# A change to a kernel

A Trainium2 kernel in Tile. Each change is traced through the code before it is run; then its result is given, and at the end why.

## The inputs

From the reference program:

~~~python
kernel_name = 'mk_sandwich_d2_jaxref_r8_be8f3e'
~~~

The reference program's inputs, by name, type and shape:

~~~text
L0_attn_x: float32 [4, 1024, 128]
L0_attn_Wqkv: float32 [384, 128]
L0_attn_Wout: float32 [128, 128]
L0_ffn_w_ln1: float32 [128]
L0_ffn_Wq: float32 [128, 1024]
L0_ffn_Wkva: float32 [128, 48]
L0_ffn_Wkvb: float32 [16, 512]
L0_ffn_Wo: float32 [1024, 128]
L0_ffn_w_ln2: float32 [128]
L0_ffn_Wgate: float32 [128, 8]
L0_ffn_expert_bias: float32 [8]
L0_ffn_Wg: float32 [8, 128, 64]
L0_ffn_Wu: float32 [8, 128, 64]
L0_ffn_Wd: float32 [8, 64, 128]
L0_ffn_sWg: float32 [1, 128, 64]
L0_ffn_sWu: float32 [1, 128, 64]
L0_ffn_sWd: float32 [1, 64, 128]
L1_attn_w_qkv: float32 [128, 384]
L1_ffn_U1: float32 [128, 32]
L1_ffn_V1: float32 [32, 512]
L1_ffn_b1: float32 [512]
L1_ffn_U2: float32 [512, 32]
L1_ffn_V2: float32 [32, 128]
L1_ffn_b2: float32 [128]
~~~

## The kernel

This version passes the check below. Parts that the changes do not touch are left out, as marked.

~~~python
import math
from collections import deque
from contextlib import ExitStack
import concourse.bass as bass
import concourse.tile as tile
from concourse import mybir
from concourse._compat import with_exitstack
from concourse.masks import make_identity
F32 = mybir.dt.float32
AF = mybir.ActivationFunctionType
ALU = mybir.AluOpType
AX = mybir.AxisListType
PSUM = bass.MemoryType.PSUM
P = 128
B, T, D = 4, 1024, 128
NT = T // P
H = 16
NG = 4
DK = 8
EPS = 1e-5
E, I = 8, 64
R = 16
NEG = -1e30
LEAST = -3e38
LIGHT, SPARE, RING = range(3)
class Task:
    def __init__(self, gen, pieces=0):
        self.gen = gen
        self.left = pieces
        self.done = False
        self.kind = None
        self.ready = 0
    def look(self, step=0):
        if self.kind is None and not self.done:
            self.piece(step)
        return self.kind
    def piece(self, step=0):
        before, said = self.kind, next(self.gen, None)
        if before is not None:
            self.left = max(0, self.left - 1)
        if said is None:
            self.done = True
            return
        self.kind, wait = said if isinstance(said, tuple) else (said, 1 if before else 0)
        self.ready = step + wait
    def finish(self):
        while not self.done:
            self.piece()
def free_size(x):
    n = 1
    for d in x.shape[1:]:
        n *= d
    return n
class Metered:
    def __init__(self, engine, name, owed):
        self.engine, self.name, self.owed = engine, name, owed
    def __getattr__(self, op):
        call = getattr(self.engine, op)
        if not callable(call):
            return call
        def counted(*args, **kw):
            if self.name == "PE":
                moving = args[1] if op == "transpose" else kw["rhs"]
                weights = args[1] if op == "transpose" else kw["lhsT"]
                rows, cols = (-(-n // 32) / 4 for n in (weights.shape[0], free_size(weights)))
                n = 128 if op == "transpose" else 2 * free_size(moving)
                self.owed["PE"] += 0.833 * n * rows * cols
            elif self.name in self.owed:
                n = max(free_size(x) for x in (*args, *kw.values()) if hasattr(x, "shape"))
                self.owed[self.name] += 190 + n * (0.82 if self.name == "ACT" else 0.45 if op == "tensor_scalar" else 1.04)
            return call(*args, **kw)
        return counted
class MeteredCore:
    def __init__(self, nc):
        self.owed = {"PE": 0.0, "ACT": 0.0, "DVE": 0.0}
        self.tensor = Metered(nc.tensor, "PE", self.owed)
        self.scalar = Metered(nc.scalar, "ACT", self.owed)
        self.vector = Metered(nc.vector, "DVE", self.owed)
        self.gpsimd, self.sync = nc.gpsimd, nc.sync
    def pass_step(self):
        gone, self.owed["PE"] = self.owed["PE"], 0.0
        for e in ("ACT", "DVE"):
            self.owed[e] = min(max(0.0, self.owed[e] - gone - 400), 3000.0)
    def behind(self):
        return max(self.owed["ACT"], self.owed["DVE"]) - self.owed["PE"]
@with_exitstack
def sandwich(ctx: ExitStack, tc: tile.TileContext, a: dict, out: bass.AP):
    nc = MeteredCore(tc.nc)
    ET = mybir.EngineType
    ctx.enter_context(tc.manual_schedule(engines={ET.PE, ET.Activation, ET.DVE, ET.Pool, ET.SP}))
    const = ctx.enter_context(tc.tile_pool(name="const", bufs=1))
    pool1 = ctx.enter_context(tc.tile_pool(name="pool1", bufs=1))
    pool2 = ctx.enter_context(tc.tile_pool(name="pool2", bufs=2))
    pool3 = ctx.enter_context(tc.tile_pool(name="pool3", bufs=3))
    pool4 = ctx.enter_context(tc.tile_pool(name="pool4", bufs=4))
    pool6 = ctx.enter_context(tc.tile_pool(name="pool6", bufs=6))
    ps_s = ctx.enter_context(tc.tile_pool(name="ps_s", bufs=3, space=PSUM))
    ps_av = ctx.enter_context(tc.tile_pool(name="ps_av", bufs=1, space=PSUM))
    ps_m = ctx.enter_context(tc.tile_pool(name="ps_m", bufs=1, space=PSUM))
    def ctile(shape, name):
        return const.tile(shape, F32, tag=name, name=name)
    def load(shape, src, name):
        t = ctile(shape, name)
        nc.sync.dma_start(out=t, in_=src)
        return t
    def mtile(name):
        return ps_m.tile([P, 512], F32, tag="m", name=name)
    def rtile(name):
        return ps_s.tile([P, 2, 512], F32, tag="s", name=name)
    xs = []
    for b in range(B):
        xb = ctile([P, NT, D], f"x{b}")
        xs.append(xb)
        if b == 0:
            nc.sync.dma_start(out=xb, in_=a["L0_attn_x"][b].rearrange("(n p) d -> p n d", p=P))
    wqkv_n = pool2.tile([P, 4, D], F32, tag="ta", name="wqkv_n")
    nc.scalar.dma_start(out=wqkv_n[:, 0:3], in_=a["L0_attn_Wqkv"].rearrange("(s p) d -> p s d", p=P))
    nc.scalar.dma_start(out=wqkv_n[:, 3], in_=a["L0_attn_Wout"])
    for b in range(1, B):
        nc.sync.dma_start(out=xs[b], in_=a["L0_attn_x"][b].rearrange("(n p) d -> p n d", p=P))
    col = lambda v: v.rearrange("(p o) -> p o", o=1)
    stage = pool1.tile([P, 5 * 512], F32, tag="h", name="stage")
    wq = stage[:, 0 : H * 64]
    wkvb = stage[0:R, 1024 : 1024 + H * 32]
    wo_n = stage[:, 1536:2048].rearrange("p (g e) -> p g e", g=NG)
    w3_n = stage[:, 2048 : 2048 + 3 * D]
    nc.sync.dma_start(out=wq, in_=a["L0_ffn_Wq"])
    nc.sync.dma_start(out=wkvb, in_=a["L0_ffn_Wkvb"])
    wo_v = a["L0_ffn_Wo"].rearrange("(g j r) e -> j r g e", g=NG, j=4)
    for j in range(4):
        nc.sync.dma_start(out=wo_n[32 * j : 32 * j + 32], in_=wo_v[j, 0:32])
    nc.sync.dma_start(out=w3_n, in_=a["L1_attn_w_qkv"])
    wkva = load([P, 48], a["L0_ffn_Wkva"], "wkva")
    wln1 = load([P, 1], col(a["L0_ffn_w_ln1"]), "wln1")
    wln2 = load([P, 1], col(a["L0_ffn_w_ln2"]), "wln2")
    cos, sin = ctile([P, T], "cos"), ctile([P, T], "sin")
    for j in range(4):
        nc.sync.dma_start(out=cos[32 * j : 32 * j + 32], in_=a["rope_cos"][32:64])
        nc.sync.dma_start(out=sin[32 * j : 32 * j + 32], in_=a["rope_sin"][32:64])
    wgate = load([P, E], a["L0_ffn_Wgate"], "wgate")
    ebias = load([P, E], a["L0_ffn_expert_bias"].partition_broadcast(P), "ebias")
    wg = load([P, E, I], a["L0_ffn_Wg"].rearrange("e c i -> c e i"), "wg")
    wu = load([P, E, I], a["L0_ffn_Wu"].rearrange("e c i -> c e i"), "wu")
    wd = load([P, E // 2, D], a["L0_ffn_Wd"].rearrange("(q w) i c -> (w i) q c", w=2), "wd")
    swg = load([P, I], a["L0_ffn_sWg"][0], "swg")
    swu = load([P, I], a["L0_ffn_sWu"][0], "swu")
    swd = load([I, D], a["L0_ffn_sWd"][0], "swd")
    u1, v1 = ctile([P, 2, 32], "u1"), ctile([64, 512], "v1")
    for k in range(2):
        nc.sync.dma_start(out=u1[:, k], in_=a["L1_ffn_U1"])
        nc.sync.dma_start(out=v1[32 * k : 32 * k + 32], in_=a["L1_ffn_V1"])
    b1 = load([P, 4], a["L1_ffn_b1"].rearrange("(f p) -> p f", p=P), "b1")
    u2 = load([P, 4, 32], a["L1_ffn_U2"].rearrange("(f p) r -> p f r", p=P), "u2")
    v2 = ctile([P, D], "v2")
# ... lines 155 to 173 left out
    for s in range(4):
        nc.tensor.transpose(psw[:, s * P : (s + 1) * P], wqkv_n[:, s, :], ident)
    nc.scalar.copy(w1.rearrange("p s e -> p (s e)"), psw)
    cmask = ctile([P, P], "cmask")
# ... lines 178 to 188 left out
    def clear(t):
        nc.gpsimd.memset(t, 0.0)
        nc.gpsimd.tensor_tensor(t[:, 1], t[:, 1], one_row.to_broadcast([P, T]), ALU.add)
    clear(strips[0])
    vs = [ctile([P, NT, H * (DK + 1) + 32 - DK - 1], f"vals{i}") for i in range(2)]
    def by_head(v, t):
        return v[:, t, 0 : H * (DK + 1)].rearrange("p t (h d) -> p t h d", h=H)
    def ones_behind(v):
        nc.gpsimd.memset(v, 0.0)
        for t in range(2):
            nc.gpsimd.memset(by_head(v, slice(4 * t, 4 * t + 4))[:, :, :, DK : DK + 1], 1.0)
    def prepare_weights():
# ... lines 201 to 223 left out
        blocks = pool1.tile([P, NG, 4, R], F32, tag="attT", name="blocks")
        nc.gpsimd.memset(blocks, 0.0)
        psw = mtile("psw")
        for g in range(NG):
            nc.tensor.transpose(psw[:, R * g : R * g + R], wkvb[:, P * g : P * g + P], ident[0:R, 0:R])
        for j in range(4):
            rows = slice(32 * j, 32 * j + 32)
            nc.vector.tensor_copy(blocks[rows, :, j, :], psw[rows, 0 : NG * R].rearrange("p (g c) -> p g c", g=NG))
        yield SPARE
        wqn_T = pool1.tile([P, NG, P], F32, tag="y1", name="wqn_T")
        wqn = pool2.tile([P, NG, P], F32, tag="ta", name="wqn")
# ... lines 235 to 237 left out
        for g in range(NG):
            nc.tensor.transpose(psw[:, g * P : (g + 1) * P], wqn[:, g], ident)
        nc.vector.tensor_copy(wqn_T.rearrange("p g x -> p (g x)"), psw)
        yield SPARE
        nc.gpsimd.tensor_copy(w2r, wq_h[:, :, 32:64])
        psw = mtile("psw")
        for g in range(NG):
            nc.tensor.matmul(
                psw[:, 64 * g : 64 * g + 64], lhsT=wqn_T[:, g, :], rhs=blocks[:, g].rearrange("p j c -> p (j c)"),
                start=True, stop=True,
# ... lines 248 to 251 left out
        for g in range(NG):
            nc.tensor.matmul(
                psw[64 * (g % 2) : 64 * (g % 2) + 64, (g // 2) * P : (g // 2 + 1) * P],
                lhsT=blocks[:, g].rearrange("p j c -> p (j c)"), rhs=wo_n[:, g, :], start=True, stop=True,
# ... lines 256 to 263 left out
        nc.gpsimd.tensor_copy(w3.rearrange("p s e -> p (s e)"), w3_n)
        nc.vector.tensor_scalar(swd, swd, 0.5, None, ALU.mult)
        nc.vector.tensor_scalar(u2, u2, 0.5, None, ALU.mult)
    def stats(src, mv, ts=range(NT)):
        for i in ts:
            yield LIGHT, 0 if i > ts[0] else 1
            st = pool3.tile([P, 6], F32, tag="st", name="st")
            nc.vector.bn_stats(st, src[:, i, :])
            nc.vector.bn_aggr(mv[:, i, :], st)
    def new_stats():
        return pool4.tile([P, NT, 2], F32, tag="mv", name="mv")
    def inv_root(v, tag="rs", ts=range(NT)):
        rs = pool4.tile([P, NT], F32, tag=tag, name="rs")
        t = slice(ts[0], ts[-1] + 1)
        nc.vector.tensor_scalar(rs[:, t], v[:, t], EPS, None, ALU.add)
        nc.gpsimd.tensor_tensor(rs[:, t], rs[:, t], minus_half[:, t], ALU.pow)
        return rs
    def scaled(dst, src, rs, mean=None, on_act=True, ts=range(NT)):
        for i in ts:
            yield LIGHT, 0 if i > ts[0] else 2
            if i == ts[0] and mean is not None and on_act:
                nb = pool4.tile([P, NT], F32, tag="nb", name="nb")
                t = slice(ts[0], ts[-1] + 1)
                nc.vector.scalar_tensor_tensor(nb[:, t], mean[:, t], -1.0, rs[:, t], ALU.mult, ALU.mult)
            o, x, r = dst[:, i, :], src[:, i, :], rs[:, i : i + 1]
            if not on_act:
                nc.vector.tensor_scalar(o, x, mean[:, i : i + 1], r, ALU.subtract, ALU.mult)
            elif mean is None:
                nc.scalar.activation(o, x, AF.Copy, scale=r)
            else:
                nc.scalar.activation(o, x, AF.Identity, bias=nb[:, i : i + 1], scale=r)
    def normed(dst, src, on_act=True, ts=range(NT)):
        mv = new_stats()
        yield from stats(src, mv, ts)
        rs = inv_root(mv[:, :, 1], ts=ts)
        yield from scaled(dst, src, rs, mv[:, :, 0], on_act, ts)
    def add_normed(b, y, on_act=True, cs=range(2), tag="xm"):
        yield LIGHT
        t = pool1.tile([P, NT, D], F32, tag=tag, name="ynorm")
        yield from normed(t, y, on_act, range(4 * cs[0], 4 * cs[-1] + 4))
        for c in cs:
            yield LIGHT
            half = slice(4 * c, 4 * c + 4)
            nc.gpsimd.tensor_tensor(xs[b][:, half], xs[b][:, half], t[:, half], ALU.add)
    def transposed(dst, srcs, weight=None):
        ps = rtile("ps_t")
        for i, src in enumerate(srcs):
            nc.tensor.transpose(ps[:, i // 4, (i % 4) * P : (i % 4 + 1) * P], src, ident)
        flat = ps.rearrange("p c x -> p (c x)")[:, 0 : P * len(srcs)]
        if weight is None:
            nc.scalar.copy(dst, flat)
        else:
            nc.scalar.activation(dst, flat, AF.Copy, scale=weight)
    def tiles(t):
        return [t[:, i, :] for i in range(NT)]
    def new_xT(name, tag="xT"):
        return pool2.tile([P, T], F32, tag=tag, name=name)
    def normed_transposed(b, xT, tag, on_act=True):
        yield LIGHT
        xn = pool1.tile([P, NT, D], F32, tag=tag, name="xn")
        yield from normed(xn, xs[b], on_act)
        yield RING, 1
        transposed(xT, tiles(xn))
    def product(w, xT, name):
        ps = rtile(name)
        n = w.shape[1]
        for c in range(2):
            nc.tensor.matmul(ps[0:n, c, :], lhsT=w, rhs=xT[:, 512 * c : 512 * c + 512], start=True, stop=True)
        return ps[0:n].rearrange("p c x -> p (c x)")
    def project(packed, w, xT, copy):
        yield RING, 1
        t = pool2.tile([P, T], F32, tag=f"packed{len(packed)}", name="packed")
        packed.append(t)
        copy(t, product(w, xT, "ps_p"))
    def spread8(n, packed, g):
        t = strips[n % 3]
        for half, src in enumerate(packed):
            for j in range(4):
                nc.sync.dma_start(
                    out=t[32 * j : 32 * j + DK, half, :], in_=src[32 * g + DK * j : 32 * g + DK * j + DK, :]
                )
        return t
    def values8(v, xT, w, copy):
        yield RING
        ps = rtile("ps_v")
        for i in range(NT):
            nc.tensor.matmul(
                ps[:, i // 4, (i % 4) * P : (i % 4 + 1) * P], lhsT=xT[:, i * P : (i + 1) * P], rhs=w,
                start=True, stop=True,
            )
        copy(
            by_head(v, slice(0, NT))[:, :, :, 0:DK],
            ps.rearrange("p c (t h d) -> p (c t) h d", t=4, h=H),
        )
    def head8(v, kt, h):
        return v[:, kt, (DK + 1) * h : (DK + 1) * h + 32]
    def negated_rows(mx, h, places):
        yield LIGHT
        neg = pool2.tile([P, 4, 4], F32, tag="neg", name="neg")
        nc.vector.tensor_reduce(neg, mx.rearrange("p t a j c -> p t (a j) c"), AX.X, ALU.max, negate=True)
        yield SPARE, 1
        ps = mtile("ps_n")
        nc.tensor.transpose(ps[0:16, 0:P], neg.rearrange("p q j -> p (q j)"), ident)
        nT = pool2.tile([16, P], F32, tag="nT", name="nT")
        nc.scalar.copy(nT, ps[0:16, 0:P])
        for q in range(4):
            at, j = slice((4 * h + q) * P, (4 * h + q + 1) * P), 4 * q
            for rows in places:
                n = rows.shape[0]
                nc.sync.dma_start(out=rows[:, at], in_=nT[j : j + n, :])
                j += n
    def out_projection(attT, w, c, evacuate):
        ps = mtile("ps_o")
        n = w.shape[1]
        for i in range(4):
            tok = slice(i * P, (i + 1) * P)
            for g in range(n):
                nc.tensor.matmul(
                    ps[:, i * P : (i + 1) * P], lhsT=attT[:, g, tok], rhs=w[:, g, :], start=g == 0, stop=g == n - 1
                )
        evacuate(c, ps.rearrange("p (i e) -> p i e", i=4))
    def to_tokens(num, dst, width):
        ps = mtile("ps_a")
        for i in range(4):
            nc.tensor.transpose(ps[:, i * P : (i + 1) * P], num[:, i * P : (i + 1) * P], ident)
        ps4 = ps.rearrange("p (i j r) -> p i j r", i=4, j=4)
        rec = pool2.tile([P, 4, 4], F32, tag="rec3", name="rec3")
        nc.vector.reciprocal(rec, ps4[:, :, :, width])
        nc.vector.tensor_tensor(
            dst.rearrange("p i (j d) -> p i j d", j=4), ps4[:, :, :, 0:width],
            rec.unsqueeze(3).to_broadcast([P, 4, 4, width]), ALU.mult,
        )
    step_now = [0]
    def strips_free(n):
        return 24 * (n - 2)
    class First:
        width, has_max, scale, pieces = DK, False, float(1.0 / math.sqrt(DK)), (21, 21)
        def __init__(self, b):
            self.b = b
            self.att_free = False
        def take_in(self):
            self.xT = new_xT("xT1")
            self.unit = {}
            yield from normed_transposed(self.b, self.xT, "xn", on_act=False)
            self.packed = []
            for s in range(2):
                yield from project(self.packed, w1[:, s], self.xT, nc.vector.tensor_copy)
            self.v = vs[self.b % 2]
            if self.b < 2:
                ones_behind(self.v)
            yield from values8(self.v, self.xT, w1[:, 2], nc.vector.tensor_copy)
        def prepare(self, g, n):
            yield LIGHT
            if 0 < n < 3:
                clear(strips[n])
            assert step_now[0] >= strips_free(n)
            self.unit[g] = spread8(n, self.packed, g)
        def rows(self, g, pp, jj):
            t = self.unit[g]
            r = slice(32 * (2 * pp + jj), 32 * (2 * pp + jj) + 32)
            return t[r, 0], t[r, 1]
        def values(self, g, kt, j):
            return head8(self.v, kt, 4 * g + j)
        def clip(self, o):
            nc.vector.tensor_scalar(o, o, float(math.exp(10.0)), float(math.exp(-10.0)), ALU.min, ALU.max)
        def result(self, g, h):
            if g == 0 and h == 0:
                self.att = pool2.tile([P, NT, D], F32, tag="y", name="att1")
            return self.att[:, 4 * h : 4 * h + 4, 32 * g : 32 * g + 32]
        def tail(self):
            b = self.b
            yield RING
            attT = pool1.tile([P, T], F32, tag="attT", name="att1T")
            transposed(attT, tiles(self.att))
            self.att_free = True
            yield RING, 1
            y = pool1.tile([P, NT, D], F32, tag="y1", name="y1")
            ps = rtile("ps_o")
            for i in range(NT):
                nc.tensor.matmul(
                    ps[:, i // 4, (i % 4) * P : (i % 4 + 1) * P], lhsT=attT[:, i * P : (i + 1) * P], rhs=w1[:, 3],
                    start=True, stop=True,
                )
            nc.vector.tensor_copy(y.rearrange("p n e -> p (n e)"), ps.rearrange("p c x -> p (c x)"))
            yield from add_normed(b, y, on_act=False)
    def roped(dst, w, xT):
        n = w.shape[1]
        rb = pool1.tile([P, T], F32, tag="rb", name="rb")
        nc.scalar.copy(rb[0:n], product(w, xT, "pa"))
        for o in range(2):
            nc.sync.dma_start(out=swapped[o:n:2, :], in_=rb[1 - o : n : 2, :])
        nc.vector.tensor_tensor(dst[0:n], rb[0:n], cos[0:n], ALU.mult)
        for c in range(2):
            yield LIGHT, 2 * (1 - c)
            cols = slice(512 * c, 512 * c + 512)
            nc.gpsimd.tensor_tensor(swapped[0:n, cols], swapped[0:n, cols], sin[0:n, cols], ALU.mult)
            nc.gpsimd.tensor_tensor(dst[0:n, cols], dst[0:n, cols], swapped[0:n, cols], ALU.add)
    class Second:
        width, has_max, scale, pieces = R, True, 0.125, (21, 75)
        def __init__(self, b):
            self.b = b
        def take_in(self):
# ... lines 466 to 469 left out
            mv = self.mv = pool3.tile([P, NT, 2], F32, tag="mv2", name="mv2")
# ... lines 471 to 473 left out
            ms = pool2.tile([P, NT], F32, tag="ms", name="ms")
# ... lines 475 to 479 left out
            xr = pool1.tile([P, NT, D], F32, tag="xn", name="xr")
            yield from scaled(xr, xs[b], r2, mv[:, :, 0])
            yield RING, 1
            self.xT = new_xT("xT2")
            transposed(self.xT, tiles(xr), wln1)
            yield SPARE, 1
            self.v = pool2.tile([P, NT, 32], F32, tag="v2", name="v2l")
# ... lines 487 to 489 left out
            for kt in range(NT):
                nc.tensor.matmul(
                    ps[:, kt * R : (kt + 1) * R], lhsT=self.xT[:, kt * P : (kt + 1) * P], rhs=wkva[:, 0:R],
                    start=True, stop=True,
                )
            nc.scalar.copy(self.v[:, :, 0:R], ps[:, 0 : NT * R].rearrange("p (t c) -> p t c", t=NT))
        def prepare(self, g, n):
            if g == 0:
                yield RING
                self.kT = pool2.tile([P, T], F32, tag="packed0", name="kT2")
# ... lines 500 to 502 left out
                rp = pool2.tile([P, T], F32, tag="packed1", name="rpk")
# ... lines 504 to 507 left out
            if g % 2 == 0:
                yield RING
                lat = self.lat = pool1.tile([P, T], F32, tag="lat", name="lat")
                nc.scalar.copy(lat, product(w2l[:, 4 * g : 4 * g + 8].rearrange("p h r -> p (h r)"), self.xT, "ps_l"))
            yield RING, 1
            rp = pool2.tile([P, T], F32, tag="packed1", name="rp")
# ... lines 514 to 522 left out
            for j in range(4):
                pp, at, h = j // 2, 64 * (j % 2), 4 * (g % 2) + j
                nc.sync.dma_start(out=t[at : at + R, pp, :], in_=self.lat[R * h : R * h + R, :])
                nc.sync.dma_start(out=t[at + 32 : at + 64, pp, :], in_=rp[32 * j : 32 * j + 32, :])
        def rows(self, g, pp, jj):
            r = slice(64 * jj, 64 * jj + 64)
            return self.unit[g][r, pp], self.kT[r]
        def values(self, g, kt, j):
            return self.v[:, kt, :]
        def clip(self, o):
            pass
        def negate(self, g, h, mx):
            return negated_rows(mx, h, [self.unit[g][R:P:64, pp] for pp in range(2)])
        def result(self, g, h):
            if g == 0 and h == 0:
                self.att = [pool2.tile([P, 4, H * R], F32, tag="y", name=f"att2{c}") for c in range(2)]
            return self.att[h][:, :, 64 * g : 64 * g + 64]
        def tail(self):
            b = self.b
            yield LIGHT
            x2 = pool1.tile([P, NT, D], F32, tag="y1", name="x2")
            yield from scaled(x2, xs[b], self.rs, self.mv[:, :, 0])
            def residual(c, ps):
                t = slice(4 * c, 4 * c + 4)
                nc.vector.tensor_tensor(x2[:, t, :], ps, x2[:, t, :], ALU.add)
            for c in range(2):
                yield RING
                attT = pool1.tile([P, 2, 512], F32, tag="attT", name="attT2")
# ... lines 551 to 559 left out
            ms = pool2.tile([P, NT], F32, tag="ms", name="ms")
# ... lines 561 to 563 left out
            xr = pool1.tile([P, NT, D], F32, tag="xm", name="xr2")
            yield from scaled(xr, x2, rs)
            yield RING, 1
            xT = pool1.tile([P, T], F32, tag="xT4", name="xTe")
            transposed(xT, tiles(xr), wln2)
            combT = []
            yield from gates(xT, combT)
            for c in range(2):
                cols = slice(512 * c, 512 * c + 512)
                for pr in range(5):
                    n = P if pr < 4 else I
                    both = lambda w: w[:, 2 * pr : 2 * pr + 2].rearrange("p e i -> p (e i)")
                    yield RING, 1
                    if pr == 0:
                        h = pool1.tile([P, 5, 512], F32, tag="h", name="h")
                    ps = rtile("pgu")
                    for k, w in enumerate((both(wg), both(wu)) if pr < 4 else (swg, swu)):
                        nc.tensor.matmul(ps[0:n, k, :], lhsT=w, rhs=xT[:, cols], start=True, stop=True)
                    th = pool2.tile([P, 512], F32, tag="ta", name="th")
                    nc.scalar.activation(th[0:n], ps[0:n, 0, :], AF.Tanh, scale=0.5)
                    sg = pool2.tile([P, 512], F32, tag="tb", name="sg")
                    nc.vector.scalar_tensor_tensor(sg[0:n], th[0:n], 1.0, ps[0:n, 0, :], ALU.add, ALU.mult)
                    if pr == 4:
                        nc.vector.tensor_tensor(h[0:n, pr, :], sg[0:n], ps[0:n, 1, :], ALU.mult)
                    else:
                        nc.vector.tensor_tensor(h[:, pr, :], sg, ps[:, 1, :], ALU.mult)
                    if pr in (1, 3):
                        yield RING, 1
                        pc = rtile("pc")
                        for k in range(2):
                            r, e = slice(32 * k, 32 * k + E), 2 * (pr - 1 + k)
                            nc.tensor.matmul(
                                pc[:, k, :], lhsT=e_sel[r, e : e + 2].rearrange("p e i -> p (e i)"), rhs=combT[c][r],
                                start=True, stop=True,
# ... lines 598 to 600 left out
                py = mtile("py")
                for i in range(4):
                    tok = slice(i * P, (i + 1) * P)
                    for pr in range(4):
                        nc.tensor.matmul(py[:, tok], lhsT=h[:, pr, tok], rhs=wd[:, pr, :], start=pr == 0, stop=False)
                    nc.tensor.matmul(py[:, tok], lhsT=h[0:I, 4, tok], rhs=swd, start=False, stop=True)
                t = slice(4 * c, 4 * c + 4)
                nc.vector.tensor_tensor(
# ... lines 609 to 611 left out
    def gates(xT, combT):
        yield SPARE, 1
        ps = mtile("ps_g")
        for i in range(NT):
            nc.tensor.matmul(
                ps[:, i * E : (i + 1) * E], lhsT=xT[:, i * P : (i + 1) * P], rhs=wgate, start=True, stop=True
            )
        g8 = lambda name: pool1.tile([P, NT, E], F32, tag=name, name=name)
        g1 = lambda name: pool1.tile([P, NT], F32, tag=name, name=name)
        over = lambda t: t.unsqueeze(2).to_broadcast([P, NT, E])
        lg = g8("lg")
        nc.vector.tensor_tensor(
# ... lines 624 to 627 left out
        top = g1("top")
        nc.vector.tensor_reduce(top, lg, AX.X, ALU.max)
        nc.vector.tensor_tensor(lg, lg, over(top), ALU.subtract)
        pe = g8("pe")
# ... lines 632 to 641 left out
        gt = pool2.tile([P, NT, E, E], F32, tag="ta", name="gt")
        eq = pool2.tile([P, NT, E, E], F32, tag="tb", name="eq")
# ... lines 644 to 654 left out
        two = g1("two")
        nc.vector.tensor_reduce(two, kept, AX.X, ALU.add)
        nc.vector.tensor_scalar(two, two, 2.0, None, ALU.mult)
        rtwo = g1("rtwo")
        nc.vector.reciprocal(rtwo, two)
        comb = pool1.tile([P, NT, 5, E], F32, tag="comb", name="comb")
# ... lines 661 to 665 left out
        ps = rtile("ps_ct")
        for i in range(NT):
            nc.tensor.transpose(
                ps[0 : 5 * E, i // 4, (i % 4) * P : (i % 4 + 1) * P], comb[:, i].rearrange("p c e -> p (c e)"), ident
            )
        for c in range(2):
            combT.append(pool2.tile([P, 512], F32, tag="pT", name="combT")[0 : 5 * E])
            nc.scalar.copy(combT[c], ps[0 : 5 * E, c, :])
    class Third:
        width, has_max, scale, pieces = DK, True, float(1.0 / math.sqrt(DK)), (21, 74)
        def __init__(self, b):
            self.b = b
            self.att_free = False
        def take_in(self):
            self.unit = {}
            self.xT = new_xT("xT3")
            yield from normed_transposed(self.b, self.xT, "xn")
            self.packed = []
            for s in range(2):
                yield from project(self.packed, w3[:, s], self.xT, nc.scalar.copy)
            self.v = vs[self.b % 2]
            yield from values8(self.v, self.xT, w3[:, 2], nc.scalar.copy)
        def prepare(self, g, n):
            yield LIGHT
            if n < 2 * B * NG + 3:
                clear(strips[n % 3])
            assert step_now[0] >= strips_free(n)
            t = spread8(n, self.packed, g)
            for j in range(4):
                nc.sync.dma_start(
                    out=t[32 * j + DK : 32 * j + DK + 1, 0].rearrange("o (q c) -> o q c", q=NT),
                    in_=no_max[j : j + 1].unsqueeze(1).to_broadcast([1, NT, P]),
                )
            self.unit[g] = t
        def rows(self, g, pp, jj):
            t = self.unit[g]
            r = slice(32 * (2 * pp + jj), 32 * (2 * pp + jj) + 32)
            return t[r, 0], t[r, 1]
        def values(self, g, kt, j):
            return head8(self.v, kt, 4 * g + j)
        def clip(self, o):
            pass
        def negate(self, g, h, mx):
            return negated_rows(mx, h, [self.unit[g][DK:P:32, 0]])
        def result(self, g, h):
            if g == 0 and h == 0:
                self.y = pool2.tile([P, NT, D], F32, tag="y", name="y3")
            return self.y[:, 4 * h : 4 * h + 4, 32 * g : 32 * g + 32]
        def tail(self, cs=range(2), beside=False):
            xm, xt, y1 = ("xn", "lat", "attT") if beside else ("xm", "xT4", "y1")
            b, ts = self.b, range(4 * cs[0], 4 * cs[-1] + 4)
            yield from add_normed(b, self.y, cs=cs, tag=xm)
            self.att_free = 1 in cs
            yield LIGHT
            xn = pool1.tile([P, NT, D], F32, tag=xm, name="xn4")
            yield from normed(xn, xs[b], ts=ts)
            yield RING, 1
            xT = pool1.tile([P, T], F32, tag=xt, name="xT4")
            transposed(xT[:, 512 * cs[0] : 512 * cs[-1] + 512], [xn[:, i, :] for i in ts])
            y = pool1.tile([P, NT, D], F32, tag=y1, name="y4")
            for c in cs:
                yield SPARE, 1
                ps = mtile("ps_r")
                w = u1.rearrange("p k r -> p (k r)")
                nc.tensor.matmul(ps[0:64, :], lhsT=w, rhs=xT[:, 512 * c : 512 * c + 512], start=True, stop=True)
                pT = pool2.tile([P, 512], F32, tag="pT", name="pT")
                nc.scalar.copy(pT[0:64], ps[0:64, :])
                for f in range(0, 4, 2):
                    yield RING, 1
                    if beside:
                        pair = pool2.tile([P, T], F32, tag=f"packed{f // 2}", name="h4")
                        h = [*h, pair[:, 0:512], pair[:, 512:T]] if f else [pair[:, 0:512], pair[:, 512:T]]
                        squares = pool1.tile([P, T], F32, tag="rb", name="sq")
                    elif f == 0:
                        h4 = pool1.tile([P, 5, 512], F32, tag="h", name="h4")
# ... lines 741 to 743 left out
                    for k in range(2):
                        r = slice(32 * k, 32 * k + 32)
                        w = v1[r, (f + k) * P : (f + k + 1) * P]
                        nc.tensor.matmul(ph[:, k, :], lhsT=w, rhs=pT[r], start=True, stop=True)
                    for k in range(2):
                        xb = pool2.tile([P, 512], F32, tag="num" if beside else "ta", name="xb")
# ... lines 750 to 752 left out
                        else:
                            sq = pool2.tile([P, 512], F32, tag="tb", name="sq")
# ... lines 755 to 757 left out
                        kept.append((sq, xb))
                    for k, (sq, xb) in enumerate(kept):
                        yield LIGHT, 2 * (1 - k)
                        nc.scalar.activation(sq, sq, AF.Tanh, scale=math.sqrt(2.0 / math.pi))
                        nc.vector.scalar_tensor_tensor(h[f + k], sq, 1.0, xb, ALU.add, ALU.mult)
                yield SPARE, 1
                pq = mtile("pq")
                for f in range(4):
                    r = slice(32 * f, 32 * f + 32)
                    nc.tensor.matmul(
                        pq[r, :], lhsT=u2[:, f, :], rhs=h[f], start=True, stop=True, tile_position=(0, 32 * f)
                    )
                qT = pool2.tile([P, 512], F32, tag="pT", name="qT4")
# ... lines 771 to 773 left out
                for i in range(4):
                    tok = slice(i * P, (i + 1) * P)
                    nc.tensor.matmul(po[:, tok], lhsT=qT[:, tok], rhs=v2, start=True, stop=True)
                nc.vector.tensor_tensor(
                    y[:, 4 * c : 4 * c + 4, :], po.rearrange("p (i e) -> p i e", i=4),
# ... lines 779 to 783 left out
    LEAD = 26
    EASY, LATE = 60, -6
    BEHIND = 1500
    def ahead(u):
        return (58, LEAD + 27) if u.width == R else (48, LEAD + 8) if u.has_max else (40, 10)
    layers = [[L(b) for b in range(B)] for L in (First, Second, Third)]
    units = [(layer[b], g) for layer in layers for b in range(B) for g in range(NG)]
    stages = [u for layer in layers for u in layer]
    inputs = [Task(u.take_in(), u.pieces[0]) for u in stages]
    prep = [Task(u.prepare(g, n), (9, 4, 5, 4)[g] if u.width == R else 1) for n, (u, g) in enumerate(units)]
    tails = [None] * len(stages)
    urgent, behind = deque(), deque()
    behind.append((150, Task(prepare_weights(), 7)))
    negated = {}
    def need_tail(k):
        while tails[k] is None or not tails[k].done:
            behind.popleft()[1].finish()
    def need_free(k):
        while not stages[k].att_free:
            behind[0][1].look(step_now[0])
            behind[0][1].piece(step_now[0])
            if behind[0][1].done:
                behind.popleft()
    def need_prep(n):
        for i in range(n + 1):
            if not prep[i].done:
                need_input(i // NG)
                prep[i].finish()
    def need_input(k):
        for i in range(k + 1):
            if not inputs[i].done:
                if i >= B:
                    need_tail(i - B)
                inputs[i].finish()
    def max_tiles(n):
        mx = {}
        for h in range(2):
            for qt in range(4 * h, 4 * h + 4):
                for c in range(h + 1):
                    for pp in range(2):
                        yield n, h, qt, c, pp, mx
    def max_step(n, h, qt, c, pp, mx):
        u, g = units[n]
        need_prep(n)
        if h not in mx:
            mx[h] = pool2.tile([P, 4, 2, 2, h + 1], F32, tag=f"mx{h}", name="mx")
        w = min(512, (qt + 1) * P - 512 * c)
        ps = ps_s.tile([P, 2, 512], F32, tag="s", name="ps_q")
        for jj in range(2):
            q, k = u.rows(g, pp, jj)
            nc.tensor.matmul(
                ps[:, jj, 0:w], lhsT=q[:, qt * P : (qt + 1) * P], rhs=k[:, 512 * c : 512 * c + w],
                start=True, stop=True,
            )
        if c == h:
            diag = ps[:, :, w - P : w]
            nc.vector.tensor_tensor(diag, diag, cmask.unsqueeze(1).to_broadcast([P, 2, P]), ALU.add)
        nc.vector.tensor_reduce(mx[h][:, qt - 4 * h, pp, :, c], ps[:, :, 0:w], AX.X, ALU.max)
        if qt == 4 * h + 3 and c == h and pp == 1:
            negated[n, h] = Task(u.negate(g, h, mx[h]))
            urgent.append(negated[n, h])
    def after(task, gen):
        yield LIGHT, 2
        task.finish()
        yield from gen
    def products(n, h, kt, state, pts, q0):
        u, g = units[n]
        last = 4 * h + 3
        if kt == 0:
            state["acc"] = ps_av.tile([P, 512], F32, tag="av", name="av")
        acc = state["acc"]
        for j in range(4):
            nc.tensor.matmul(
                acc[32 * j : 32 * j + 32, q0:512], lhsT=u.values(g, kt, j), rhs=pts[j // 2][:, j % 2, q0:512],
                start=kt == 0, stop=kt == last, tile_position=(0, 32 * j),
            )
        if kt == last:
            num = pool2.tile([P, 512], F32, tag="num", name="num")
            nc.scalar.copy(num, acc)
            def back():
                yield SPARE, 2
                to_tokens(num, u.result(g, h), u.width)
            k = n // NG
            if g == 0 and h == 0 and k > 0:
                if u.width == R or stages[k - 1].width == R:
                    need_free(k - 1)
                elif k > 1:
                    need_free(k - 2)
            urgent.append(Task(back()))
            halves = k == len(stages) - 1
            if g == NG - 1 and (h == 1 or halves):
                gen, left = (u.tail((h,), h == 1), 37) if halves else (u.tail(), u.pieces[1])
                tails[k] = Task(after(urgent[-1], gen), left)
                behind.append((min(24 * NG * (k + 2) - 6, 24 * len(units)), tails[k]))
    def scores(n, h, kt, pps):
        u, g = units[n]
        q0 = max(0, kt * P - 512 * h)
        tiles = [ps_s.tile([P, 2, 512], F32, tag="s", name="ps_k") for pp in pps]
        for pp, ps in zip(pps, tiles):
            for jj in range(2):
                q, k = u.rows(g, pp, jj)
                nc.tensor.matmul(
                    ps[:, jj, q0:512], lhsT=k[:, kt * P : (kt + 1) * P], rhs=q[:, 512 * h + q0 : 512 * h + 512],
                    start=True, stop=True,
                )
        return tiles, q0
    def weigh(n, h, kt, ps, q0):
        u, g = units[n]
        pt = pool6.tile([P, 2, 512], F32, tag="pt", name="pt")
        nc.scalar.activation(pt[:, :, q0:512], ps[:, :, q0:512], AF.Exp, scale=u.scale)
        u.clip(pt[:, :, q0:512])
        if kt >= 4 * h:
            nc.gpsimd.affine_select(
                out=pt[:, :, q0 : q0 + P], in_=pt[:, :, q0 : q0 + P], compare_op=ALU.is_ge, fill=0.0, base=0,
                pattern=[[0, 2], [1, P]], channel_multiplier=-1,
            )
        return pt
    def pick(at, taken):
        step_now[0] = at
        fits = lambda t: t.look(at) not in taken and t.ready <= at and not t.done
        while urgent and urgent[0].done:
            urgent.popleft()
        for t in urgent:
            if not t.done and fits(t):
                return t
        found = []
        i = next((i for i, t in enumerate(prep) if not t.done), None)
        if i is not None and inputs[i // NG].done and at >= 24 * i - ahead(units[i][0])[0]:
            found.append((24 * i - ahead(units[i][0])[1], prep[i]))
        k = next((k for k, t in enumerate(inputs) if not t.done), None)
        if k is not None and at >= 24 * NG * (k - 1) and (k < B or tails[k - B] and tails[k - B].done):
            found.append((24 * NG * k - ahead(stages[k])[0], inputs[k]))
        while behind and behind[0][1].done:
            behind.popleft()
        if behind:
            before, late = 0, math.inf
            for due, t in behind:
                before += t.left if t is not behind[0][1] else 0
                late = min(late, due - 1.6 * before)
            found.append((late, behind[0][1]))
        found = [(due - at - 1.6 * t.left, n, t) for n, (due, t) in enumerate(found) if fits(t)]
        slack, _, t = min(found, default=(math.inf, 0, None))
        return t if slack < EASY and (slack < LATE or nc.behind() < BEHIND) else None
    def other_work(at, light=4):
        taken = set()
        nc.pass_step()
        while t := pick(at, taken):
            if t.kind == LIGHT:
                light -= 1
                if not light:
                    taken.add(LIGHT)
            else:
                taken.add(t.kind)
            t.piece(at)
    maxima = deque(
        (24 * n + i, m) for n in range(len(units)) if units[n][0].has_max for i, m in enumerate(max_tiles(n))
    )
    waiting = deque()
    def next_products(keep):
        if len(waiting) > keep:
            products(*waiting.popleft())
    at = 0
    for n, (u, g) in enumerate(units):
        need_prep(n)
        for h in range(2):
            if u.has_max and not negated[n, h].done:
                negated[n, h].finish()
            state = {}
            for kt in range(4 * h + 4):
                if not u.has_max:
                    (a0, a1), q0 = scores(n, h, kt, (0, 1))
                    pts = [weigh(n, h, kt, ps, q0) for ps in (a0, a1)]
                    next_products(1)
                    for _ in range(2):
                        at += 1
                        if maxima and maxima[0][0] <= at + LEAD:
                            max_step(*maxima.popleft()[1])
                else:
                    pts = []
                    for pp in range(2):
                        (ps,), q0 = scores(n, h, kt, (pp,))
                        pts.append(weigh(n, h, kt, ps, q0))
                        at += 1
                        if maxima and maxima[0][0] <= at + LEAD:
                            max_step(*maxima.popleft()[1])
                        if pp == 0 and u.width != R:
                            next_products(0)
                    if u.width == R:
                        next_products(0)
                other_work(at)
                waiting.append((n, h, kt, state, pts, q0))
    while waiting:
        products(*waiting.popleft())
# ... lines 977 to 983 left out
_INS = [
# ... lines 985 to 989 left out
def _rope_tables(np):
    freqs = np.float32(1.0) / np.float32(100000.0) ** (np.arange(0, 32, 2, dtype=np.float32) / np.float32(32))
    ang = np.outer(freqs, np.arange(T, dtype=np.float32)).astype(np.float32)
    cos, sin = np.ones((2, 64, T), np.float32), np.zeros((2, 64, T), np.float32)
    for o in range(2):
        cos[:, 32 + o :: 2] = np.cos(ang)
        sin[:, 32 + o :: 2] = np.sin(ang) if o else -np.sin(ang)
    return cos.reshape(P, T), sin.reshape(P, T)
def kernel(**inputs):
    import numpy as np
    import concourse.bacc as bacc
    from concourse.bass_utils import run_bass_kernel_spmd
    nc = bacc.Bacc("TRN2", target_bir_lowering=False, num_devices=1)
    given = {n: np.ascontiguousarray(inputs[n]) for n in _INS}
    given["rope_cos"], given["rope_sin"] = _rope_tables(np)
    arrays, aps = {}, {}
    for name, v in given.items():
        arrays[f"in_{name}_dram"] = v
        aps[name] = nc.dram_tensor(
            f"in_{name}_dram", v.shape, mybir.dt.from_np(v.dtype), kind="ExternalInput"
        ).ap()
    out = nc.dram_tensor("out_0_dram", (B, T, D), F32, kind="ExternalOutput").ap()
# ... lines 1012 to 1016 left out
~~~

## The check

Each version is built for the chip and then run in the instruction-level simulator with its race detector on. The run must end, and the outputs must be finite and agree with the reference within bounds. A version can fail by a data race, a semaphore race, a deadlock, NaN or inf, wrong values, a read of memory that it has not written, or a refusal by the build. The simulator fills memory that was never written with NaN and refuses most reads of bytes that still belong to an earlier tile. Tile gives a tile its slot at its first write; tiles of one tag take their slots in the order in which the code first writes them, while other ready work may be reordered; a deadlock over slots is found when the kernel is built. The race detector takes semaphore waits and drains, with what follows from them, as order. Queue order serves between TensorE's matmuls and transposes, except in the row-tile case below; on another engine it does not order a compute instruction's write after an earlier compute instruction's read, whatever the distance. It also counts as data races, when nothing orders them, two engines on one PSUM bank and 32-partition quadrant, reads included; two matmuls from different row tiles of one tiling mode into one bank and quadrant; and two Pool instructions in which different Q7 cores both read or both write the same 16 partitions, the cores being counted from each operand's start partition. A wait on an engine's compute instruction covers its earlier compute instructions. Most reads of SBUF or PSUM bytes last written under another tensor's name are refused, padding included.

## Change 1, to the kernel above

~~~diff
--- before.py
+++ after.py
@@ -22,6 +22,7 @@
 R = 16
 NEG = -1e30
 LEAST = -3e38
+HOLD1, HOLD2, GAPS = 1500, 2500, (1,)
 LIGHT, SPARE, RING = range(3)
 class Task:
     def __init__(self, gen, pieces=0):
@@ -52,8 +53,8 @@
         n *= d
     return n
 class Metered:
-    def __init__(self, engine, name, owed):
-        self.engine, self.name, self.owed = engine, name, owed
+    def __init__(self, engine, name, core):
+        self.engine, self.name, self.core, self.owed = engine, name, core, core.owed
     def __getattr__(self, op):
         call = getattr(self.engine, op)
         if not callable(call):
@@ -65,6 +66,10 @@
                 rows, cols = (-(-n // 32) / 4 for n in (weights.shape[0], free_size(weights)))
                 n = 128 if op == "transpose" else 2 * free_size(moving)
                 self.owed["PE"] += 0.833 * n * rows * cols
+                self.core.time += 0.833 * n * rows * cols
+                if (rows, cols) != self.core.shape:
+                    self.core.shape = rows, cols
+                    self.core.time += 200
             elif self.name in self.owed:
                 n = max(free_size(x) for x in (*args, *kw.values()) if hasattr(x, "shape"))
                 self.owed[self.name] += 190 + n * (0.82 if self.name == "ACT" else 0.45 if op == "tensor_scalar" else 1.04)
@@ -73,9 +78,10 @@
 class MeteredCore:
     def __init__(self, nc):
         self.owed = {"PE": 0.0, "ACT": 0.0, "DVE": 0.0}
-        self.tensor = Metered(nc.tensor, "PE", self.owed)
-        self.scalar = Metered(nc.scalar, "ACT", self.owed)
-        self.vector = Metered(nc.vector, "DVE", self.owed)
+        self.time, self.shape = 0.0, None
+        self.tensor = Metered(nc.tensor, "PE", self)
+        self.scalar = Metered(nc.scalar, "ACT", self)
+        self.vector = Metered(nc.vector, "DVE", self)
         self.gpsimd, self.sync = nc.gpsimd, nc.sync
     def pass_step(self):
         gone, self.owed["PE"] = self.owed["PE"], 0.0
@@ -83,6 +89,22 @@
             self.owed[e] = min(max(0.0, self.owed[e] - gone - 400), 3000.0)
     def behind(self):
         return max(self.owed["ACT"], self.owed["DVE"]) - self.owed["PE"]
+class Banks:
+    def __init__(self, nc, banks):
+        self.nc, self.banks, self.free = nc, banks, [0.0] * 8
+    def take(self, hold, gaps=(0,)):
+        at, gap = min(
+            ((i, g) for g in gaps for i in range(8 - g)), key=lambda c: max(self.free[c[0]], self.free[c[0] + c[1]])
+        )
+        for i in {at, at + gap}:
+            self.free[i] = max(self.nc.time, self.free[at], self.free[at + gap]) + hold
+        return self.banks[:, at] if not gap else self.banks[:, at : at + gap + 1 : gap]
+    def keep(self, hold=math.inf):
+        at = min(range(8), key=lambda i: self.free[i])
+        self.free[at] = hold
+        return at, self.banks[:, at]
+    def give_back(self, at, hold):
+        self.free[at] = self.nc.time + hold
 @with_exitstack
 def sandwich(ctx: ExitStack, tc: tile.TileContext, a: dict, out: bass.AP):
     nc = MeteredCore(tc.nc)
@@ -94,9 +116,8 @@
     pool3 = ctx.enter_context(tc.tile_pool(name="pool3", bufs=3))
     pool4 = ctx.enter_context(tc.tile_pool(name="pool4", bufs=4))
     pool6 = ctx.enter_context(tc.tile_pool(name="pool6", bufs=6))
-    ps_s = ctx.enter_context(tc.tile_pool(name="ps_s", bufs=3, space=PSUM))
-    ps_av = ctx.enter_context(tc.tile_pool(name="ps_av", bufs=1, space=PSUM))
-    ps_m = ctx.enter_context(tc.tile_pool(name="ps_m", bufs=1, space=PSUM))
+    psum = ctx.enter_context(tc.tile_pool(name="psum", bufs=1, space=PSUM))
+    banks = Banks(nc, psum.tile([P, 8, 512], F32, tag="ps", name="ps"))
     def ctile(shape, name):
         return const.tile(shape, F32, tag=name, name=name)
     def load(shape, src, name):
@@ -104,9 +125,9 @@
         nc.sync.dma_start(out=t, in_=src)
         return t
     def mtile(name):
-        return ps_m.tile([P, 512], F32, tag="m", name=name)
+        return banks.take(HOLD1)
     def rtile(name):
-        return ps_s.tile([P, 2, 512], F32, tag="s", name=name)
+        return banks.take(HOLD2, (1,))
     xs = []
     for b in range(B):
         xb = ctile([P, NT, D], f"x{b}")
@@ -828,7 +849,7 @@
         if h not in mx:
             mx[h] = pool2.tile([P, 4, 2, 2, h + 1], F32, tag=f"mx{h}", name="mx")
         w = min(512, (qt + 1) * P - 512 * c)
-        ps = ps_s.tile([P, 2, 512], F32, tag="s", name="ps_q")
+        ps = banks.take(500 + 2 * 1.9 * w + (400 if c == h else 0), GAPS)
         for jj in range(2):
             q, k = u.rows(g, pp, jj)
             nc.tensor.matmul(
@@ -850,8 +871,8 @@
         u, g = units[n]
         last = 4 * h + 3
         if kt == 0:
-            state["acc"] = ps_av.tile([P, 512], F32, tag="av", name="av")
-        acc = state["acc"]
+            state["acc"] = banks.keep()
+        bank, acc = state["acc"]
         for j in range(4):
             nc.tensor.matmul(
                 acc[32 * j : 32 * j + 32, q0:512], lhsT=u.values(g, kt, j), rhs=pts[j // 2][:, j % 2, q0:512],
@@ -860,6 +881,7 @@
         if kt == last:
             num = pool2.tile([P, 512], F32, tag="num", name="num")
             nc.scalar.copy(num, acc)
+            banks.give_back(bank, 1200)
             def back():
                 yield SPARE, 2
                 to_tokens(num, u.result(g, h), u.width)
@@ -878,7 +900,7 @@
     def scores(n, h, kt, pps):
         u, g = units[n]
         q0 = max(0, kt * P - 512 * h)
-        tiles = [ps_s.tile([P, 2, 512], F32, tag="s", name="ps_k") for pp in pps]
+        tiles = [banks.take(500 + 1.7 * 2 * (512 - q0), GAPS) for pp in pps]
         for pp, ps in zip(pps, tiles):
             for jj in range(2):
                 q, k = u.rows(g, pp, jj)
~~~

### Trace

1. Hunks in order:
 - New constants `HOLD1, HOLD2, GAPS = 1500, 2500, (1,)`.
 - `Metered` takes the core instead of `owed`. PE calls add to `core.time`, plus 200 when the weight shape changes.
 - `MeteredCore` gains `time` and `shape`.
 - New class `Banks`: `free[8]`, with `take`, `keep` and `give_back`.
 - The pools `ps_s` (3 x 2 banks), `ps_av` (1) and `ps_m` (1) become one tile `[P, 8, 512]`, tag `ps`.
 - `mtile` returns one bank, `rtile` two adjacent ones.
 - `max_step` and `scores` take pairs. `products` keeps one bank and gives it back after the copy into `num`.

2. Metering. `core.owed` exists before the three `Metered` objects are built. `self.core.shape` is set by line 2 of `__init__`. `rows, cols` is an unpacked generator, compared as a tuple. Only build-time numbers change. Closed.

3. Space and shapes. 8 x 512 x 4 B = 16 KiB per partition, all of PSUM, as 6 + 1 + 1 banks before. `banks[:, at : at + 2 : 1]` is `[P, 2, 512]`, with `at` at most 6 from `range(8 - g)`. `banks[:, at]` is `[P, 512]`. Each matmul still writes within one bank. `rearrange("p c x -> p (c x)")` stays contiguous. Closed by the range.

4. Ordering across engines. One tile never changes slot, so slot release no longer orders reuse. Access history must do it, and it tracks banks for pairs of different engines. For PE, ACT read, PE, the second matmul waits for the read, which waited for the first matmul. Disjoint columns of a bank are covered too. Between two TensorE writes only queue order remains. The Trainium skill's PSUM page says that writes from different row tiles of one tiling mode into one bank x quadrant collide and that software must synchronise them.

5. Question: can the accumulator's bank be taken while held? `keep` sets `inf`. `waiting` is FIFO, so `give_back` of one (n, h) precedes the next `keep`. One held bank leaves finite pairs, and `min` chooses one of those. Closed by `self.free[at] = hold`.

6. Which requests hold two results live before any read? In the printed parts of `transposed`, `project`, `values8`, `negated_rows`, `to_tokens` and `max_step`, the reader is emitted before another take. Parts of `tail`, `take_in` and `prepare_weights` are left out and not judged. `scores` called with `(0, 1)` by `First` is different: `tiles = [banks.take(...) for pp in pps]` takes both before any matmul, and `weigh` reads only after all four matmuls. The old pool gave distinct slots. Now distinctness depends on `take`.

7. `take` refuses nothing: it returns the pair whose larger `free` is least, even one just taken. `nc.time` does not move between the two takes. The update loop also reads what it wrote: with base b and hold h, `free[at] = b + h`, then `free[at + 1] = b + 2h`. The second take therefore avoids the first pair only if a disjoint pair ends earlier than b + 2h. Against a pair (at - 1, at) with an idle lower neighbour the bound is only b + h.

8. Do the free times run ahead of `time`, so that `time` cannot restore a margin? A full step takes h = 500 + 1.7 x 1024 = 2241, thus 4482 for a pair. Two pairs over about three usable ones add 2988 per step. PE time is 853 for scores, 853 for products and 400 for two shape changes: 2106. They run ahead, and at q0 = 384 still 1247 against about 1040.

9. Consider three pairs ending at x <= y <= z. A full step leaves z, x + 4482, y + 4482. The next step at q0 = 128 has 2h = 3612. Its first take moves z to z + 3612; the second finds x + 4482 as the alternative. If z - x < 870 and no ring take intervenes, the just-taken pair is smaller and is taken again. The same 870 margin appears at each of the three diagonal drops in each half, and `First` has 32 halves.

10. First trips by hand, assuming the setup `psw` (creation left out) is one `mtile`.
 - Setup puts `psw` in bank 0, then four ring pairs: (1,2), (3,4), (5,6), (0,1). Time is about 6598.
 - h = 0, kt = 0: pairs (2,3), (4,5). kt = 1: (6,7), (0,1). kt = 2: (2,3), (4,5); then `keep` takes bank 6. kt = 3: (0,1), (2,3). All distinct.
 - h = 1, kt = 0: (4,5), (0,1). kt = 1: (2,3), (4,5). The h = 0 accumulator is then returned with free = time + 1200, about 15370, far below its neighbours.
 - kt = 2: first take (6,7), b about 15370, ends about 17611 and 19852. Other pairs: (0,1) 19856, (2,3) 20172, (4,5) 22784. The second take is again (6,7).

11. The last margin is about 4 units and depends on the unseen setup, so this exact step is not certain. The mechanism is: `give_back` keeps inserting a bank priced by lagging `time` while the other pairs are priced by the inflated queue, so with an idle neighbour it makes one pair much cheaper than the rest. No line excludes the live pair. Over 192 `First` steps a repeat is very likely.

12. Consequence. `rows` gives `r = slice(32 * (2 * pp + jj), ...)`: pp = 0 uses row tiles 0 and 32, pp = 1 uses 64 and 96. With the same pair, `ps[:, 0]` receives row tile 0 and then row tile 64 in one bank and all quadrants. No reader lies between, hence no semaphore. TensorE queue order does not serve across row tiles of one tiling mode in one bank and quadrant. The detector counts this as a PSUM race. The values would also be wrong, since both `weigh` calls read the second scores, but that surfaces only at the comparison.

13. `Second` and `Third` call `scores` with one pp and weigh it at once. `max_step` reduces before the next take. A reuse there is ordered by the reader. Two `jj` writes always occupy two distinct banks.

14. Weighing: metering, space, accumulator holding and cross-engine reuse close. The double take in `First`'s `scores` does not close, since `take` is a timing guess without a liveness test. The forecast is a TensorE row-tile conflict in one PSUM bank, met before wrong outputs are compared. The remaining doubt is whether the build-time numbers happen to avoid every repeat.

Verdict before the run: it fails with a data race (chance of passing: 22 in 100).

### Result

The version failed with a data race.

~~~text
PsumBankConflict: PSUM bank conflict (core 0): PE WRITE(ps_78) and the earlier PE WRITE(ps_78) both use PSUM bank 6, partitions 0-31, and nothing orders them: the earlier instruction is PE instruction #65 and engine PE is only synchronized with PE instructions through #64. PSUM collision: two Tensor Engine matmuls from different row tiles (stationary operands at SBUF partitions 0 and 64, tiling mode 32x128) write the same PSUM bank quadrant (partitions 0-127 and 0-127) without ordering. The PE array runs different row tiles of one tiling mode concurrently; on trn2 this is NRT error 1004 (PSUM_COLLISION) at 4 or more fp32 columns per matmul and silently wrong sums at 1-2 columns.
Prior Instruction I-371 :  PE Matmult wait:S[Activation_49]>=15 out=[dt.float32@ps_78_set+3072:[[4096, 128], [1, 512]]] in=[dt.float32@strips0_180_set+512:[[2048, 32], [1, 512]], dt.float32@strips0_180_set+1280:[[2048, 32], [1, 128]]] start_tensor_calc=True stop_tensor_calc=True tile_size=(32, 128) tile_position=(0, 0) 
Current Instruction I-373 :  PE Matmult out=[dt.float32@ps_78_set+3072:[[4096, 128], [1, 512]]] in=[dt.float32@strips0_180_set+131584:[[2048, 32], [1, 512]], dt.float32@strips0_180_set+132352:[[2048, 32], [1, 128]]] start_tensor_calc=True stop_tensor_calc=True tile_size=(32, 128) tile_position=(64, 0) 
~~~

## Trying a fix

Step 10 found it, with step 12 giving the collision. Offset 3072 is bank 6; q offset 512 is h = 1 and k offset 1280 is kt = 2. I-371 (row tile 0) and I-373 (row tile 64) are `scores`' `ps[:, 0]` for pp 0 and 1.

~~~diff
--- before.py
+++ after.py
@@ -93,8 +93,10 @@
     def __init__(self, nc, banks):
         self.nc, self.banks, self.free = nc, banks, [0.0] * 8
-    def take(self, hold, gaps=(0,)):
+    def take(self, hold, gaps=(0,), live=()):
         at, gap = min(
-            ((i, g) for g in gaps for i in range(8 - g)), key=lambda c: max(self.free[c[0]], self.free[c[0] + c[1]])
+            ((i, g) for g in gaps for i in range(8 - g) if i not in live and i + g not in live),
+            key=lambda c: max(self.free[c[0]], self.free[c[0] + c[1]]),
         )
+        self.last = {at, at + gap}
         for i in {at, at + gap}:
             self.free[i] = max(self.nc.time, self.free[at], self.free[at + gap]) + hold
@@ -901,5 +903,8 @@
         u, g = units[n]
         q0 = max(0, kt * P - 512 * h)
-        tiles = [banks.take(500 + 1.7 * 2 * (512 - q0), GAPS) for pp in pps]
+        tiles, live = [], set()
+        for pp in pps:
+            tiles.append(banks.take(500 + 1.7 * 2 * (512 - q0), GAPS, live))
+            live |= banks.last
         for pp, ps in zip(pps, tiles):
             for jj in range(2):
~~~

The second take cannot touch a bank of the first. Three banks at most, the live pair and the accumulator, leave five in at most three runs, so an adjacent pair with finite times always remains. Printed takes elsewhere emit their reader first, which orders the next matmul. No PSUM is added. The remaining risk is a left-out line that holds a result across another take, or a partly read bank; both look unlikely. Chance of passing: 85 in 100.

The patched version passed the check.

The run confirms the repair in the simulator; the patched version was not run on a chip. It cures the fault: the two live pairs are now disjoint, and no wait is added. The forecast's "Printed takes elsewhere emit their reader first" says more than is printed: the readers of `pc` and `ph`, for example, fall in left-out lines, so that part was a guess. Only the free choice of the second pair is given up.

## Why change 1 failed

The rule is on the Trainium skill's PSUM page: two TensorE writes from different row tiles of one tiling mode into one bank and quadrant collide, and queue order does not separate them. Before the change, `ps_s` with `bufs=3` gave the two live tiles of `scores` separate slots. On a chip the same page gives error 1004 at 4 or more fp32 columns, and here there are 512.

The trace in hindsight. The forecast was right. Steps 6, 7, 10 and 12 decided it. Two details are false. Step 8 sets 1247 against about 1040 at q0 = 384, but `next_products(1)` runs two steps late, so the products there have q0 = 128 and the PE time is 213 + 640 + 400 = 1253: on that step the free times do not run ahead, though on full steps they do. Step 10 calls the returned bank 6 far below its neighbours, but bank 7 stood lower, at about 11797, left idle while bank 6 was held; it is the other pairs that stood higher. Neither detail changes the forecast. Recounting step 10 puts the just-taken (6,7) at 19850 against 19855 for (0,1), a margin of about 5. Step 10 rested on an assumed single `mtile` for the setup `psw`, whose creation is left out, and step 11 said so; the failing run, which stops at that very step, bears the assumption out. Recounting step 9 gives 4481.6 - 3611.2 = 870.4. The wrong scores named in step 12 cannot arise in the patched version, since its second take excludes the banks in `live`.

To carry over. When a pool's slots are replaced by a hand-written PSUM bank chooser driven by estimated times, check every place that takes two results before either is read. An estimate that lacks an explicit exclusion of live banks can hand out the same pair twice.
